# A change to a kernel

A Trainium2 kernel in Tile for eight cores. Each change is traced through the code before it is run; then its result is given, and at the end why.

## The inputs

From the reference program:

~~~python
kernel_name = 'mk_prb_d1_jaxref_r8_8adad0'
~~~

The reference program's inputs, by name, type and shape, before any split over the cores:

~~~text
L0_attn_x: bfloat16 [2, 1024, 256]
L0_attn_Wq_sem: bfloat16 [256, 512]
L0_attn_Wk_sem: bfloat16 [256, 128]
L0_attn_Wq_geo: bfloat16 [256, 512]
L0_attn_Wk_geo: bfloat16 [256, 128]
L0_attn_Wv: bfloat16 [256, 256]
L0_attn_Wo: bfloat16 [1024, 256]
L0_attn_logit_scale: bfloat16 [16]
L0_ffn_router_w: bfloat16 [16, 256]
L0_ffn_expert_bias: bfloat16 [16]
L0_ffn_gate_proj: bfloat16 [16, 256, 224]
L0_ffn_up_proj: bfloat16 [16, 256, 224]
L0_ffn_down_proj: bfloat16 [16, 224, 256]
~~~

## The kernel

This version passes the check below.

~~~python
import numpy as np
import ml_dtypes
from concourse import mybir, bass
BF = mybir.dt.bfloat16
F32 = mybir.dt.float32
AF = mybir.ActivationFunctionType
ALU = mybir.AluOpType
AX = mybir.AxisListType
NEG = -1.0e9
def input_shard_spec():
    return {"L0_attn_x": ("core_a", None, None)}
def _tables():
    p = np.arange(128)
    ident = np.eye(128, dtype=np.float32)
    ind = np.zeros((128, 2, 7), np.float32)
    for t in range(128):
        ind[t, 0, t // 32] = 1 / 64
    for t in range(96):
        ind[t, 1, 4 + t // 32] = 1 / 64
    selg = np.zeros((128, 4, 128), np.float32)
    for hh in range(2):
        for half in range(2):
            for m in range(128):
                selg[half * 64 + (2 * hh + m // 64) * 16 + m % 16, hh * 2 + half, m] = 1
    ms = (np.arange(4)[None] == p[:, None] // 32).astype(np.float32)
    mg = (np.arange(8)[None] == p[:, None] // 16).astype(np.float32)
    mv = np.zeros((128, 4, 8), np.float32)
    for pl in range(4):
        for q in range(128):
            mv[q, pl, 2 * pl + q // 64] = 1
    st1 = np.concatenate([ident, ind.reshape(128, -1), ms, mg], axis=1)
    rep = lambda a, n: np.repeat(a.reshape(128, -1), n, axis=1)
    st2 = np.concatenate([selg.reshape(128, -1), rep(ms, 32), rep(mg, 32), rep(ms, 15), rep(mg, 15), rep(mv, 15)], axis=1)
    inv = 10000.0 ** (-np.arange(16) * 2 / 32.0)
    cs, dm, dynf = [], [], []
    for c in range(4):
        pos0 = 224 * c + np.arange(128)
        pos1 = np.concatenate([224 * c + 128 + np.arange(96), 896 + 32 * c + np.arange(32)])
        pos = np.concatenate([pos0, pos1, 896 + np.arange(128)]).astype(np.float64)
        ang = inv[p % 16][:, None] * pos[None]
        mS = np.full((128, 2, 15), NEG, np.float32)
        vis = np.ones((128, 2), np.float32)
        corr = np.ones((128, 2), np.float32)
        for tt, ps in enumerate((pos0, pos1)):
            for t in range(128):
                for j in range(14):
                    if 64 * j + 63 <= ps[t]:
                        mS[t, tt, j] = 0
                if ps[t] < 63:
                    vis[t, tt] = 0
                    corr[t, tt] = 15.0 / 142.0
        corr[96:, 1] = 0
        mL = np.zeros((128, 143), np.float32)
        mL[:, 14] = NEG
        for r in range(128):
            q = 32 * c + r % 32
            mL[r, 15 + q + 1:] = NEG
        cs.append(np.concatenate([np.cos(ang), np.sin(ang)], axis=1))
        dm.append(np.concatenate([mS.reshape(128, -1), mL], axis=1))
        dynf.append(np.concatenate([vis, corr], axis=1))
    b = ml_dtypes.bfloat16
    return st1.astype(b), st2.astype(b), np.stack(cs).astype(b), np.stack(dm).astype(b), np.stack(dynf).astype(np.float32)
def kernel(tc, ins, outs):
    with (
        tc.sbuf_pool(name="sb", bufs=1) as sb,
        tc.sbuf_pool(name="wk", bufs=3) as wk,
        tc.psum_pool(name="pacc", bufs=1) as pacc,
        tc.psum_pool(name="pgu", bufs=2) as pgu,
        tc.psum_pool(name="pat", bufs=3) as pat,
    ):
        rx = sb.tile([128, 3, 8, 7], BF, name="rx")
        yall = [sb.tile([128, 8, 256], BF, name=f"yall{t}") for t in range(2)]
        with tc.collective(
            replica_groups=[list(range(8))], shared_outs=[rx[:], yall[0][:], yall[1][:]], sems=3
        ) as cc, tc.manual_schedule():
            _body(tc, ins, outs, cc, rx, yall, sb, wk, pacc, pgu, pat)
def _body(tc, ins, outs, cc, rx, yall, sb, wk, pacc, pgu, pat):
    nc = tc.nc
    x = ins["L0_attn_x"]
    names = ("st1", "st2", "cs", "dm", "dynf")
    tabs = dict(zip(names, _tables()))
    T = {n: nc.inline_tensor(a, name="tab_" + n) for n, a in tabs.items()}
    xa = sb.tile([128, 3, 256], BF, name="xa")
    st1 = sb.tile([128, 154], BF, name="st1")
    st2 = sb.tile([128, tabs["st2"].shape[1]], BF, name="st2")
    cst = sb.tile([128, 768], BF, name="cst")
    dm = sb.tile([128, 173], BF, name="dm")
    dynf = sb.tile([128, 4], F32, name="dynf")
    wqs = sb.tile([128, 2, 512], BF, name="wqs")
    wqg = sb.tile([128, 2, 512], BF, name="wqg")
    wks = sb.tile([128, 2, 128], BF, name="wks")
    wkg = sb.tile([128, 2, 128], BF, name="wkg")
    wv = sb.tile([128, 2, 256], BF, name="wv")
    wo = sb.tile([128, 8, 256], BF, name="wo")
    wr = sb.tile([16, 256], BF, name="wr")
    biasb = sb.tile([128, 16], BF, name="biasb")
    lsb = sb.tile([128, 16], BF, name="lsb")
    W = [[sb.tile([128, 2, 4, 224], BF, name=f"w{a}{g}") for g in range(4)] for a in range(2)]
    stg = [[sb.tile([128, 4, 2, 224], BF, name=f"stg{a}{g}") for g in range(4)] for a in range(2)]
    wd = sb.tile([128, 4, 7, 256], BF, name="wd")
    kview = lambda n: ins[n][:, :].rearrange("(p k) n -> p k n", k=2)
    nc.sync.dma_start(out=xa[:, 2], in_=x[0, 896:1024, :])
    nc.scalar.dma_start(out=st1[:], in_=T["st1"][:, :])
    pid = nc.sync.partition_id()
    c224 = nc.sync.snap((pid & 3) * 224)
    nc.scalar.dma_start(out=wkg[:], in_=kview("L0_attn_Wk_geo"))
    nc.sync.dma_start(out=xa[:, 0], in_=x[0, bass.ds(c224, 128), :])
    apid = nc.scalar.partition_id()
    a224 = nc.scalar.snap((apid & 3) * 224)
    c32 = nc.sync.snap((pid & 3) * 32)
    nc.sync.dma_start(out=xa[96:128, 1], in_=x[0, bass.ds(c32 + 896, 32), :])
    nc.scalar.dma_start(out=xa[0:96, 1], in_=x[0, bass.ds(a224 + 128, 96), :])
    nc.sync.dma_start(out=wqg[:], in_=kview("L0_attn_Wq_geo"))
    c = nc.sync.snap(pid & 3)
    dyn = lambda t: t[bass.ds(c, 1), :, :].rearrange("o p n -> p (o n)")
    nc.sync.dma_start(out=wr[:], in_=ins["L0_ffn_router_w"][:, :])
    nc.sync.dma_start(out=cst[:], in_=dyn(T["cs"]))
    def load_gu(g):
        for a, n in enumerate(("L0_ffn_gate_proj", "L0_ffn_up_proj")):
            nc.sync.dma_start(
                out=stg[a][g][:].rearrange("p e k i -> p e (k i)"),
                in_=ins[n][4 * g:4 * g + 4].rearrange("e (p k) i -> p e (k i)", k=2))
    def load_d(g):
        nc.sync.dma_start(
            out=wd[:, g].rearrange("p k d -> p (k d)"),
            in_=ins["L0_ffn_down_proj"][4 * g:4 * g + 4].rearrange("e i d -> (e i d)").rearrange("(p f) -> p f", p=128))
    def relay(eng, a, g):
        eng.tensor_copy(out=W[a][g][:], in_=stg[a][g][:].rearrange("p e k i -> p k e i"))
    nc.sync.dma_start(out=biasb[:], in_=ins["L0_ffn_expert_bias"][:].unsqueeze(0).to_broadcast([128, 16]))
    load_gu(0)
    nc.sync.dma_start(out=wqs[:], in_=kview("L0_attn_Wq_sem"))
    nc.sync.dma_start(out=lsb[:], in_=ins["L0_attn_logit_scale"][:].unsqueeze(0).to_broadcast([128, 16]))
    nc.sync.dma_start(out=wv[:], in_=kview("L0_attn_Wv"))
    nc.sync.dma_start(out=wks[:], in_=kview("L0_attn_Wk_sem"))
    load_d(0)
    ident = st1[:, 0:128]
    ms = st1[:, 142:146]
    mg = st1[:, 146:154]
    ind = st1[:, 128:142].rearrange("p (a b) -> p a b", a=2)
    o = 0
    cut = []
    for n in (512, 128, 256, 60, 120, 480):
        cut.append(st2[:, o:o + n])
        o += n
    selg = cut[0].rearrange("p (a b) -> p a b", a=4)
    mqs, mqg, mks, mkg = cut[1:5]
    mvx = cut[5].rearrange("p (a b) -> p a b", a=4)
    cos = cst[:, 0:384]
    sin = cst[:, 384:768]
    mS = dm[:, 0:30].rearrange("p (a b) -> p a b", a=2)
    mL = dm[:, 30:173]
    vis = dynf[:, 0:2]
    corr = dynf[:, 2:4]
    def at(shape, dt, name):
        return pat.tile(shape, dt, name=name, tag="at")
    ones = sb.tile([128, 256], BF, name="ones")
    mhalf = sb.tile([128, 1], F32, name="mhalf")
    movX = sb.tile([128, 2, 143], BF, name="movX")
    movG = sb.tile([128, 143], BF, name="movG")
    OT = sb.tile([128, 8, 128], BF, name="OT")
    warm = sb.tile([128, 1], F32, name="warm")
    nc.vector.memset(ones[:], 1.0)
    nc.gpsimd.memset(mhalf[:], -0.5)
    nc.vector.memset(movG[:, 14:15], 0.0)
    nc.scalar.activation(out=warm[:], in_=ones[:, 0:1], func=AF.Exp)
    dpid = nc.vector.partition_id()
    boff = nc.vector.snap((dpid & 4) * 7)
    def warm_pe(n):
        pw = at([128, 256], F32, "pwarm")
        for i in range(n):
            nc.tensor.matmul(pw[:], lhsT=ones[:, 0:128], rhs=ones[:], start=True, stop=True)
    warm_pe(15)
    lnrs = sb.tile([128, 1], F32, name="lnrs")
    nc.gpsimd.memset(lnrs[:], float(-0.5 * np.log(32.0)))
    st = sb.tile([128, 3, 6], F32, name="st")
    mvr = sb.tile([128, 3, 2], F32, name="mvr")
    ve = sb.tile([128, 3], F32, name="ve")
    rstd = sb.tile([128, 3], F32, name="rstd")
    negm = sb.tile([128, 3], F32, name="negm")
    xn = sb.tile([128, 3, 256], BF, name="xn")
    def stats(t):
        nc.vector.bn_stats(out=st[:, t], in_=xa[:, t])
        nc.vector.bn_aggr(out=mvr[:, t], in_=st[:, t])
        nc.vector.tensor_scalar(out=ve[:, t:t + 1], in0=mvr[:, t, 1:2], scalar1=1e-5, scalar2=None, op0=ALU.add)
        nc.gpsimd.tensor_tensor(out=rstd[:, t:t + 1], in0=ve[:, t:t + 1], in1=mhalf[:], op=ALU.pow)
        nc.vector.tensor_scalar(out=negm[:, t:t + 1], in0=mvr[:, t, 0:1], scalar1=-1.0, scalar2=None, op0=ALU.mult)
    def norm(t):
        nc.vector.tensor_scalar(out=xn[:, t], in0=xa[:, t], scalar1=negm[:, t:t + 1], scalar2=rstd[:, t:t + 1], op0=ALU.add, op1=ALU.mult)
    wkA = sb.tile([128, 2, 2, 4, 16], BF, name="wkA")
    wkB = sb.tile([128, 2, 2, 4, 16], BF, name="wkB")
    wqP = sb.tile([128, 2, 2, 16, 16], BF, name="wqP")
    stats(2)
    norm(2)
    stats(0)
    stats(1)
    norm(0)
    norm(1)
    for kc in range(2):
        src = wkg[:, kc].rearrange("p (v h f) -> p h v f", v=4, h=2)
        nc.scalar.copy(out=wkA[:, kc], in_=src)
        nc.scalar.mul(out=wkB[:, kc, 0], in_=src[:, 1], mul=-1.0)
        nc.scalar.copy(out=wkB[:, kc, 1], in_=src[:, 0])
    for kc in range(2):
        nc.gpsimd.tensor_copy(out=wqP[:, kc], in_=wqg[:, kc].rearrange("p (v h f) -> p h v f", v=16, h=2))
    pxl = at([128, 2, 128], BF, "pxl")
    for kc in range(2):
        nc.tensor.transpose(pxl[:, kc], xn[:, 2, kc::2], ident)
    nc.scalar.copy(out=movX[:, :, 15:143], in_=pxl[:])
    warm_pe(4)
    xT = sb.tile([128, 2, 256], BF, name="xT")
    pxT = at([128, 2, 256], BF, "pxT")
    for t in range(2):
        for kc in range(2):
            nc.tensor.transpose(pxT[:, kc, 128 * t:128 * t + 128], xa[:, t, kc::2], ident)
    nc.scalar.copy(out=xT[:], in_=pxT[:])
    pwr = at([128, 2, 16], BF, "pwr")
    for kc in range(2):
        nc.tensor.transpose(pwr[:, kc], wr[:, kc::2], ident[0:16, 0:16])
    wrT = sb.tile([128, 2, 16], BF, name="wrT")
    nc.scalar.copy(out=wrT[:], in_=pwr[:])
    xnT = sb.tile([128, 2, 256], BF, name="xnT")
    pxn = at([128, 2, 256], BF, "pxn")
    for t in range(2):
        for kc in range(2):
            nc.tensor.transpose(pxn[:, kc, 128 * t:128 * t + 128], xn[:, t, kc::2], ident)
    nc.scalar.copy(out=xnT[:, 0], in_=pxn[:, 0])
    nc.vector.tensor_copy(out=xnT[:, 1], in_=pxn[:, 1])
    plg = at([128, 3, 16], F32, "plg")
    for t in range(2):
        for kc in range(2):
            nc.tensor.matmul(plg[:, t], lhsT=xT[:, kc, 128 * t:128 * t + 128], rhs=wrT[:, kc], start=(kc == 0), stop=(kc == 1))
    for kc in range(2):
        nc.tensor.matmul(plg[:, 2], lhsT=ones[:, 0:128], rhs=wrT[:, kc], start=(kc == 0), stop=(kc == 1))
    pay = sb.tile([128, 3, 7], BF, name="pay")
    pp = at([128, 2, 8], F32, "pp")
    for kc in range(2):
        for t in range(2):
            nc.tensor.matmul(pp[:, kc, 0:7], lhsT=xn[:, t, kc::2], rhs=ind[:, t], start=(t == 0), stop=(t == 1))
        nc.tensor.matmul(pp[:, kc, 7:8], lhsT=xn[:, 2, kc::2], rhs=ones[:, 0:1], start=True, stop=True)
    nc.scalar.copy(out=pay[:, 0:2], in_=pp[:, :, 0:7])
    nc.scalar.copy(out=movX[:, :, 14], in_=pp[:, :, 7])
    pkA = at([128, 384], F32, "pkA")
    pkB = at([128, 384], F32, "pkB")
    for w, ps in ((wkA, pkA), (wkB, pkB)):
        wf = [w[:, kc].rearrange("p a b f -> p (a b f)") for kc in range(2)]
        for kc in range(2):
            nc.tensor.matmul(ps[:, 0:256], lhsT=wf[kc], rhs=xnT[:, kc], start=(kc == 0), stop=(kc == 1))
        for kc in range(2):
            nc.tensor.matmul(ps[:, 256:384], lhsT=wf[kc], rhs=movX[:, kc, 15:143], start=(kc == 0), stop=(kc == 1))
    cs = sb.tile([128, 16], F32, name="csum")
    nc.vector.tensor_copy(out=cs[:], in_=plg[:, 2])
    lg = sb.tile([128, 2, 16], F32, name="lg")
    mx8 = sb.tile([128, 2, 8], F32, name="mx8")
    for t in range(2):
        nc.vector.scalar_tensor_tensor(out=lg[:, t], in0=cs[:], scalar=negm[:, t:t + 1], in1=plg[:, t], op0=ALU.mult, op1=ALU.add)
    for t in range(2):
        nc.vector.scalar_tensor_tensor(out=lg[:, t], in0=lg[:, t], scalar=rstd[:, t:t + 1], in1=biasb[:], op0=ALU.mult, op1=ALU.add)
    for t in range(2):
        nc.vector.max(out=mx8[:, t], in_=lg[:, t])
    ngt = sb.tile([128, 2, 16], F32, name="ngt")
    keep = sb.tile([128, 2, 16], F32, name="keep")
    nc.vector.tensor_tensor(out=ngt[:], in0=lg[:], in1=mx8[:, :, 0:1].to_broadcast([128, 2, 16]), op=ALU.subtract)
    nc.vector.tensor_tensor(out=keep[:], in0=lg[:], in1=mx8[:, :, 3:4].to_broadcast([128, 2, 16]), op=ALU.is_ge)
    ew = sb.tile([128, 2, 16], F32, name="ew")
    nc.scalar.activation(out=ew[:], in_=ngt[:], func=AF.Exp)
    sc = sb.tile([128, 16], F32, name="sc")
    nc.scalar.activation(out=sc[:], in_=lsb[:], func=AF.Exp, bias=lnrs[:])
    scs = sb.tile([128, 4], F32, name="scs")
    scg = sb.tile([128, 2], F32, name="scg")
    tmps = sb.tile([128, 2, 16], F32, name="tmps")
    def d_scale():
        v4 = tmps[:, 0].rearrange("p (a b) -> p a b", a=4)
        v2 = tmps[:, 1].rearrange("p (a b) -> p a b", a=2)
        nc.vector.tensor_tensor(out=v4, in0=sc[:].rearrange("p (a b) -> p a b", a=4), in1=ms.unsqueeze(1).to_broadcast([128, 4, 4]), op=ALU.mult)
        nc.vector.tensor_tensor(out=v2, in0=sc[:].rearrange("p (a b) -> p a b", a=2), in1=mg.unsqueeze(1).to_broadcast([128, 2, 8]), op=ALU.mult)
        nc.vector.tensor_reduce(out=scs[:], in_=v4, axis=AX.X, op=ALU.add)
        nc.vector.tensor_reduce(out=scg[:], in_=v2, axis=AX.X, op=ALU.add)
    ka = wk.tile([128, 384], F32, name="ka")
    kb = wk.tile([128, 384], F32, name="kb")
    kr = wk.tile([128, 224], F32, name="kr")
    krs = wk.tile([128, 7], F32, name="krs")
    nc.vector.tensor_tensor(out=ka[:], in0=pkA[:], in1=cos, op=ALU.mult)
    nc.vector.tensor_tensor(out=kb[:], in0=pkB[:], in1=sin, op=ALU.mult)
    nc.vector.tensor_tensor(out=kr[:], in0=ka[:, 0:224], in1=kb[:, 0:224], op=ALU.add)
    nc.vector.tensor_reduce(out=krs[:], in_=kr[:].rearrange("p (a b) -> p a b", a=7), axis=AX.X, op=ALU.add)
    nc.vector.tensor_scalar(out=pay[:, 2], in0=krs[:], scalar1=1.0 / 64, scalar2=None, op0=ALU.mult)
    cc.remote_dma_broadcast_einops(rx[:], pay[:], remote_sem=cc.sems[0], repeat="R p k f -> S p k R f")
    cc.wait_inc(cc.sems[0], 16, acquire=[rx[:]])
    for a in range(2):
        nc.gpsimd.memset(stg[a][1][:, 0, 0, 0:1], 0.0)
    nc.gpsimd.memset(dynf[:, 0:1], 0.0)
    nc.gpsimd.memset(OT[:], 0.0)
    nc.vector.tensor_tensor(out=ew[:], in0=ew[:], in1=keep[:], op=ALU.mult)
    wsum = sb.tile([128, 2], F32, name="wsum")
    nc.vector.tensor_reduce(out=wsum[:], in_=ew[:], axis=AX.X, op=ALU.add)
    nc.vector.reciprocal(out=wsum[:], in_=wsum[:])
    wx = sb.tile([128, 2, 16, 32], BF, name="wx")
    nc.vector.tensor_scalar(out=wx[:, 0], in0=ew[:, 0].unsqueeze(2).to_broadcast([128, 16, 32]), scalar1=wsum[:, 0:1], scalar2=None, op0=ALU.mult)
    nc.scalar.activation(out=wx[:, 1], in_=ew[:, 1].unsqueeze(2).to_broadcast([128, 16, 32]), func=AF.Copy, scale=wsum[:, 1:2])
    nc.vector.tensor_tensor(out=movG[:, 15:143], in0=ka[:, 256:384], in1=kb[:, 256:384], op=ALU.add)
    relay(nc.vector, 0, 0)
    relay(nc.vector, 1, 0)
    QS = sb.tile([128, 4, 256], BF, name="QS")
    QX = sb.tile([128, 2, 2, 256], BF, name="QX")
    for half in range(2):
        pq = at([128, 2, 256], F32, "pq")
        for hh in range(2):
            for kc in range(2):
                nc.tensor.matmul(pq[:, hh], lhsT=wqP[:, kc, half, 8 * hh:8 * hh + 8].rearrange("p a f -> p (a f)"), rhs=xnT[:, kc], start=(kc == 0), stop=(kc == 1))
        nc.scalar.copy(out=QX[:, half], in_=pq[:])
    pwb = at([128, 4, 256], BF, "pwb")
    wb = sb.tile([128, 4, 256], BF, name="wb")
    for g in range(4):
        for t in range(2):
            nc.tensor.transpose(pwb[:, g, 128 * t:128 * t + 128], wx[:, t, 4 * g:4 * g + 4].rearrange("p a b -> p (a b)"), ident)
    nc.scalar.copy(out=wb[:, 0:2], in_=pwb[:, 0:2])
    nc.vector.tensor_copy(out=wb[:, 2:4], in_=pwb[:, 2:4])
    for a in range(2):
        pq = at([128, 2, 256], F32, "pq")
        for g in range(2):
            for kc in range(2):
                nc.tensor.matmul(pq[:, g], lhsT=wqs[:, kc, (2 * a + g) * 128:(2 * a + g + 1) * 128], rhs=xnT[:, kc], start=(kc == 0), stop=(kc == 1))
        nc.scalar.copy(out=QS[:, 2 * a:2 * a + 2], in_=pq[:])
    qc = wk.tile([128, 4, 256], BF, name="qc")
    qs = wk.tile([128, 4, 256], BF, name="qs")
    QX4 = QX[:].rearrange("p a b n -> p (a b) n")
    QG = sb.tile([128, 2, 2, 256], BF, name="QG")
    def d_qrope1():
        nc.vector.tensor_tensor(out=qc[:], in0=QX4, in1=cos[:, 0:256].unsqueeze(1).to_broadcast([128, 4, 256]), op=ALU.mult)
    def d_qrope2():
        nc.vector.tensor_tensor(out=qs[:], in0=QX4, in1=sin[:, 0:256].unsqueeze(1).to_broadcast([128, 4, 256]), op=ALU.mult)
    def d_qrope3():
        nc.vector.tensor_tensor(out=QG[:, 0], in0=qc[:, 0:2], in1=qs[:, 2:4], op=ALU.subtract)
        nc.vector.tensor_tensor(out=QG[:, 1], in0=qc[:, 2:4], in1=qs[:, 0:2], op=ALU.add)
    wksR = sb.tile([128, 2, 4, 4, 32], BF, name="wksR")
    wvR = sb.tile([128, 2, 4, 2, 64], BF, name="wvR")
    def p_repk():
        for kc in range(2):
            nc.gpsimd.tensor_copy(out=wksR[:, kc], in_=wks[:, kc].rearrange("p (g d) -> p g d", g=4).unsqueeze(2).to_broadcast([128, 4, 4, 32]))
    def p_repv():
        for kc in range(2):
            nc.gpsimd.tensor_copy(out=wvR[:, kc], in_=wv[:, kc].rearrange("p (g d) -> p g d", g=4).unsqueeze(2).to_broadcast([128, 4, 2, 64]))
    acc = pacc.tile([128, 2, 256], F32, name="acc")
    first = [True]
    def accum(tt, lhsT, rhs, last=False):
        nc.tensor.matmul(acc[:, tt], lhsT=lhsT, rhs=rhs, start=first[0], stop=last, skip_group_check=True)
        first[0] = False
    qmS = sb.tile([128, 4, 4, 32], BF, name="qmS")
    qmG = sb.tile([128, 2, 2, 8, 32], BF, name="qmG")
    KsR = sb.tile([128, 4, 143], BF, name="KsR")
    KgR = sb.tile([128, 4, 143], BF, name="KgR")
    VR = sb.tile([128, 4, 15], BF, name="VR")
    VL = sb.tile([128, 4, 2, 64], BF, name="VL")
    VrT = sb.tile([15, 4, 128], BF, name="VrT")
    Kbs = sb.tile([128, 4, 4, 15], BF, name="Kbs")
    Kbg = sb.tile([128, 4, 8, 15], BF, name="Kbg")
    Vbd = sb.tile([128, 8, 8, 15], BF, name="Vbd")
    VWo = sb.tile([120, 2, 256], BF, name="VWo")
    PT = sb.tile([120, 2, 256], BF, name="PT")
    P = sb.tile([128, 32, 15], BF, name="P")
    def d_qmS():
        nc.vector.tensor_tensor(
            out=qmS[:], in0=QS[:, :, 224:256].unsqueeze(2).to_broadcast([128, 4, 4, 32]),
            in1=mqs.rearrange("p (a b) -> p a b", a=4).unsqueeze(1).to_broadcast([128, 4, 4, 32]), op=ALU.mult)
    def d_qmG():
        for hh in range(2):
            nc.vector.tensor_tensor(
                out=qmG[:, hh], in0=QG[:, :, hh, 224:256].unsqueeze(2).to_broadcast([128, 2, 8, 32]),
                in1=mqg.rearrange("p (a b) -> p a b", a=8).unsqueeze(1).to_broadcast([128, 2, 8, 32]), op=ALU.mult)
    def s_vl():
        pv = at([128, 4, 64], F32, "pv")
        for kc in range(2):
            nc.tensor.matmul(pv[:].rearrange("p a b -> p (a b)"), lhsT=movX[:, kc, 15:143], rhs=wv[:, kc], start=(kc == 0), stop=(kc == 1))
        nc.scalar.copy(out=VL[:], in_=pv[:].unsqueeze(2).to_broadcast([128, 4, 2, 64]))
    def d_pool():
        rxv = rx[:].rearrange("p k r f -> p k (r f)")[:, :, bass.ds(boff, 28)].rearrange("p k (j two) -> p k j two", two=2)
        nc.vector.tensor_tensor(out=movX[:, :, 0:14], in0=rxv[:, 0:2, :, 0], in1=rxv[:, 0:2, :, 1], op=ALU.add)
        nc.vector.tensor_tensor(out=movG[:, 0:14], in0=rxv[:, 2, :, 0], in1=rxv[:, 2, :, 1], op=ALU.add)
    def s_k(a):
        ps = at([128, 2, 143], F32, "pk")
        for g in range(2):
            for kc in range(2):
                nc.tensor.matmul(ps[:, g], lhsT=wksR[:, kc, 2 * a + g].rearrange("p a b -> p (a b)"), rhs=movX[:, kc], start=(kc == 0), stop=(kc == 1))
        for g in range(2):
            nc.scalar.mul(out=KsR[:, 2 * a + g], in_=ps[:, g], mul=scs[:, 2 * a + g:2 * a + g + 1])
    def s_kg(a):
        ps = at([128, 2, 143], F32, "pk")
        for g in range(2):
            nc.tensor.matmul(ps[:, g], lhsT=selg[:, 2 * a + g], rhs=movG[:], start=True, stop=True)
        nc.vector.tensor_scalar(out=KgR[:, 2 * a:2 * a + 2], in0=ps[:], scalar1=scg[:, a:a + 1], scalar2=None, op0=ALU.mult)
    def s_v():
        ps = at([128, 4, 15], F32, "pvr")
        for g in range(4):
            for kc in range(2):
                nc.tensor.matmul(ps[:, g], lhsT=wvR[:, kc, g].rearrange("p a b -> p (a b)"), rhs=movX[:, kc, 0:15], start=(kc == 0), stop=(kc == 1))
        nc.scalar.copy(out=VR[:], in_=ps[:])
    def s_vT():
        pt = at([15, 4, 128], BF, "pvt")
        for g in range(4):
            nc.tensor.transpose(pt[:, g], VR[:, g], ident)
        nc.scalar.copy(out=VrT[:], in_=pt[:])
    def d_bd():
        nc.vector.tensor_tensor(out=Kbs[:], in0=KsR[:, :, 0:15].unsqueeze(2).to_broadcast([128, 4, 4, 15]),
                                in1=mks.rearrange("p (a b) -> p a b", a=4).unsqueeze(1).to_broadcast([128, 4, 4, 15]), op=ALU.mult)
        nc.vector.tensor_tensor(out=Kbg[:], in0=KgR[:, :, 0:15].unsqueeze(2).to_broadcast([128, 4, 8, 15]),
                                in1=mkg.rearrange("p (a b) -> p a b", a=8).unsqueeze(1).to_broadcast([128, 4, 8, 15]), op=ALU.mult)
    def d_vbd():
        for g in range(4):
            nc.vector.tensor_tensor(out=Vbd[:, 2 * g:2 * g + 2], in0=VR[:, g].unsqueeze(1).unsqueeze(1).to_broadcast([128, 2, 8, 15]),
                                    in1=mvx[:, 2 * (g % 2):2 * (g % 2) + 2].rearrange("p a (h j) -> p a h j", j=15), op=ALU.mult)
    def s_vwo():
        ps = at([128, 2, 256], F32, "pvw")
        for hh in range(2):
            for pl in range(4):
                nc.tensor.matmul(ps[0:120, hh], lhsT=Vbd[:, 4 * hh + pl].rearrange("p a b -> p (a b)"), rhs=wo[:, 4 * hh + pl], start=(pl == 0), stop=(pl == 3))
        nc.scalar.copy(out=VWo[:], in_=ps[0:120])
    keepS = {}
    def s_S():
        ps = at([128, 2, 240], F32, "pS")
        keepS["pS"] = ps
        for tt in range(2):
            tk = slice(128 * tt, 128 * tt + 128)
            nc.tensor.matmul(ps[:, tt], lhsT=ident, rhs=mS[:, tt].unsqueeze(1).to_broadcast([128, 16, 15]), start=True, stop=False, skip_group_check=True)
            for g in range(4):
                nc.tensor.matmul(ps[:, tt, 60 * g:60 * g + 60], lhsT=QS[:, g, tk], rhs=Kbs[:, g].rearrange("p a b -> p (a b)"), start=False, stop=False, skip_group_check=True)
            for hh in range(2):
                for half in range(2):
                    nc.tensor.matmul(ps[:, tt, 120 * hh:120 * hh + 120], lhsT=QG[:, half, hh, tk], rhs=Kbg[:, 2 * hh + half].rearrange("p a b -> p (a b)"), start=False, stop=(half == 1), skip_group_check=True)
    th = lambda ap: ap.rearrange("p (t h) -> p t h", t=2)
    nmx = sb.tile([128, 32], F32, name="nmx")
    E = sb.tile([128, 32, 15], F32, name="E")
    Eb = sb.tile([128, 32, 15], BF, name="Eb")
    sm = sb.tile([128, 32], F32, name="sm")
    def d_S1():
        S3 = keepS["pS"][:].rearrange("p t (h j) -> p (t h) j", j=15)
        nc.vector.tensor_reduce(out=nmx[:], in_=S3, axis=AX.X, op=ALU.max, negate=True)
        nc.vector.tensor_tensor(out=th(nmx[:]), in0=th(nmx[:]), in1=vis.unsqueeze(2).to_broadcast([128, 2, 16]), op=ALU.mult)
        for tt in range(2):
            hs_ = slice(16 * tt, 16 * tt + 16)
            nc.vector.scalar_tensor_tensor(out=E[:, hs_], in0=S3[:, hs_], scalar=vis[:, tt:tt + 1], in1=nmx[:, hs_].unsqueeze(2).to_broadcast([128, 16, 15]), op0=ALU.mult, op1=ALU.add)
    def a_S():
        nc.scalar.activation(out=Eb[:], in_=E[:], func=AF.Exp)
    def d_S2():
        nc.vector.tensor_reduce(out=sm[:], in_=Eb[:], axis=AX.X, op=ALU.add)
        nc.vector.reciprocal(out=sm[:], in_=sm[:])
        nc.vector.tensor_tensor(out=th(sm[:]), in0=th(sm[:]), in1=corr.unsqueeze(2).to_broadcast([128, 2, 16]), op=ALU.mult)
        nc.vector.tensor_tensor(out=P[:], in0=Eb[:], in1=sm[:].unsqueeze(2).to_broadcast([128, 32, 15]), op=ALU.mult)
    def s_PT():
        pt = at([120, 2, 2, 128], BF, "pPT")
        for tt in range(2):
            for hh in range(2):
                nc.tensor.transpose(pt[:, hh, tt], P[:, 16 * tt + 8 * hh:16 * tt + 8 * hh + 8].rearrange("p a b -> p (a b)"), ident)
        nc.scalar.copy(out=PT[:], in_=pt[:].rearrange("p a b n -> p a (b n)"))
    def s_att(tt):
        for hh in range(2):
            accum(tt, PT[:, hh, 128 * tt:128 * tt + 128], VWo[:, hh])
    El = sb.tile([128, 4, 143], BF, name="El")
    Pl = sb.tile([128, 4, 143], BF, name="Pl")
    lsum = sb.tile([128, 4], F32, name="lsum")
    lmx = sb.tile([128, 4], F32, name="lmx")
    def s_loc(a):
        ps = at([128, 2, 143], F32, "pSl")
        keepS[a] = ps
        for s in range(2):
            g = 2 * a + s
            nc.tensor.matmul(ps[:, s], lhsT=ident, rhs=mL, start=True, stop=False)
            nc.tensor.matmul(ps[:, s], lhsT=qmS[:, g].rearrange("p a b -> p (a b)"), rhs=KsR[:, g], start=False, stop=False)
            for half in range(2):
                nc.tensor.matmul(ps[:, s], lhsT=qmG[:, a, half, 4 * s:4 * s + 4].rearrange("p a b -> p (a b)"), rhs=KgR[:, 2 * a + half], start=False, stop=(half == 1))
    def d_lmax(a):
        nc.vector.tensor_reduce(out=lmx[:, 2 * a:2 * a + 2], in_=keepS[a][:], axis=AX.X, op=ALU.max, negate=True)
    def a_loc(a):
        for s in range(2):
            g = 2 * a + s
            nc.scalar.activation(out=El[:, g], in_=keepS[a][:, s], func=AF.Exp, bias=lmx[:, g:g + 1], scale=1.0, accum_out=lsum[:, g:g + 1])
    def d_lnorm():
        nc.vector.reciprocal(out=lsum[:], in_=lsum[:])
        for g in range(4):
            nc.vector.tensor_scalar(out=Pl[:, g], in0=El[:, g], scalar1=lsum[:, g:g + 1], scalar2=None, op0=ALU.mult)
    PlT = sb.tile([128, 4, 128], BF, name="PlT")
    PrT = sb.tile([15, 4, 128], BF, name="PrT")
    def s_lT():
        pt = at([128, 2, 4, 128], BF, "plT")
        for g in range(4):
            nc.tensor.transpose(pt[:, 0, g], Pl[:, g, 15:143], ident)
        for g in range(4):
            nc.tensor.transpose(pt[0:15, 1, g], Pl[:, g, 0:15], ident)
        nc.scalar.copy(out=PlT[:], in_=pt[:, 0])
        nc.scalar.copy(out=PrT[:], in_=pt[0:15, 1])
    def s_lO():
        ps = at([128, 4, 128], F32, "plO")
        keepS["lO"] = ps
        for g in range(4):
            nc.tensor.matmul(ps[:, g], lhsT=VL[:, g].rearrange("p a b -> p (a b)"), rhs=PlT[:, g], start=True, stop=False)
            nc.tensor.matmul(ps[:, g], lhsT=VrT[:, g], rhs=PrT[:, g], start=False, stop=True)
    def d_lO():
        ps = keepS["lO"]
        for hpar in range(2):
            rows = slice(64 * hpar, 64 * hpar + 64)
            nc.vector.tensor_copy(
                out=OT[rows, :, 96:128],
                in_=ps[rows].rearrange("p g (l two q) -> p (g l) two q", two=2, q=32)[:, :, hpar])
    def s_lWo():
        for hp in range(8):
            accum(1, OT[:, hp], wo[:, hp])
    def act(u):
        chunks, t0, tn = u
        pg = pgu.tile([128, 512], F32, name="pg", tag="pg")
        pu = pgu.tile([128, 512], F32, name="pu", tag="pu")
        n = len(chunks)
        v3 = lambda ap: ap[:, 0:n * tn].rearrange("p (j n) -> p j n", n=tn)
        for a, ps in enumerate((pg, pu)):
            for j, (g, k) in enumerate(chunks):
                for kc in range(2):
                    nc.tensor.matmul(ps[:, j * tn:(j + 1) * tn], lhsT=W[a][g][:, kc].rearrange("p e i -> p (e i)")[:, k::7], rhs=xnT[:, kc, t0:t0 + tn], start=(kc == 0), stop=(kc == 1))
        s = wk.tile([128, 512], BF, name="s_act", tag="s_act")
        nc.scalar.activation(out=s[:, 0:n * tn], in_=pg[:, 0:n * tn], func=AF.Silu)
        t = wk.tile([128, 512], BF, name="t_act", tag="t_act")
        nc.vector.tensor_tensor(out=t[:, 0:n * tn], in0=pu[:, 0:n * tn], in1=s[:, 0:n * tn], op=ALU.mult)
        h = wk.tile([128, 512], BF, name="h_act", tag="h_act")
        gs = [g for g, k in chunks]
        if gs[0] == gs[-1]:
            wbv = wb[:, gs[0], t0:t0 + tn].unsqueeze(1).to_broadcast([128, n, tn])
        else:
            assert n == 2
            wbv = wb[:, gs[0]:gs[1] + 1, t0:t0 + tn]
        nc.vector.tensor_tensor(out=v3(h), in0=v3(t), in1=wbv, op=ALU.mult)
        return h
    def down(u, h, last=False):
        chunks, t0, tn = u
        for j, (g, k) in enumerate(chunks):
            for q in range(tn // 128):
                tt = t0 // 128 + q
                accum(tt, h[:, j * tn + 128 * q:j * tn + 128 * q + 128], wd[:, g, k], last=(last and j == len(chunks) - 1))
    units = []
    early = [(g, k) for g in range(2) for k in range(7)]
    for i in range(7):
        units.append((early[2 * i:2 * i + 2], 0, 256))
    for tt in range(2):
        for g in (2, 3):
            units.append(([(g, k) for k in range(4)], 128 * tt, 128))
            units.append(([(g, k) for k in range(4, 7)], 128 * tt, 128))
    y = [sb.tile([128, 256], BF, name=f"y{t}") for t in range(2)]
    def finish(tt):
        nc.vector.tensor_tensor(out=y[tt][:], in0=acc[:, tt], in1=xa[:, tt], op=ALU.add)
        cc.remote_dma_broadcast_einops(yall[tt][:], y[tt][:], remote_sem=cc.sems[1 + tt], repeat="R p f -> S p R f")
        cc.wait_inc(cc.sems[1 + tt], 16, acquire=[yall[tt][:]])
        yv = yall[tt]
        out = outs[0]
        for b in range(2):
            ob = out[b, 0:896, :].rearrange("(c q) d -> q c d", q=224)
            if tt == 0:
                nc.sync.dma_start(out=ob[0:128], in_=yv[:, 4 * b:4 * b + 4])
            else:
                nc.sync.dma_start(out=ob[128:224], in_=yv[0:96, 4 * b:4 * b + 4])
                nc.scalar.dma_start(out=out[b, 896:1024, :].rearrange("(c q) d -> q c d", q=32), in_=yv[96:128, 4 * b:4 * b + 4])
    nc.sync.dma_start(out=dynf[:], in_=dyn(T["dynf"]))
    nc.sync.dma_start(out=dm[:], in_=dyn(T["dm"]))
    nc.sync.dma_start(out=st2[:], in_=T["st2"][:, :])
    load_gu(1)
    load_d(1)
    nc.sync.dma_start(out=wo[:], in_=ins["L0_attn_Wo"][:, :].rearrange("(h p) d -> p h d", p=128))
    load_gu(2)
    load_d(2)
    load_gu(3)
    load_d(3)
    def relay_p(g):
        return lambda: (relay(nc.gpsimd, 0, g), relay(nc.gpsimd, 1, g))
    steps = {
        0: [s_vl, p_repk, p_repv, relay_p(1), d_scale],
        1: [d_qrope1, d_qrope2, relay_p(2)],
        2: [d_qrope3, d_qmS, d_qmG, d_pool, relay_p(3)],
        3: [lambda: s_k(0), lambda: s_k(1), s_v, lambda: s_kg(0), lambda: s_kg(1), d_bd],
        4: [s_S, s_vT, d_vbd, d_S1],
        5: [lambda: s_loc(0), lambda: s_loc(1), lambda: d_lmax(0), lambda: d_lmax(1), a_S, lambda: a_loc(0), lambda: a_loc(1), d_S2],
        6: [s_vwo, d_lnorm],
        8: [s_PT, s_lT],
        9: [s_lO, d_lO],
        10: [lambda: s_att(0)],
        13: [lambda: s_att(1)],
        14: [s_lWo],
    }
    hs = {}
    for i, u in enumerate(units):
        hs[i] = act(u)
        for f in steps.get(i, []):
            f()
        if i >= 1:
            down(units[i - 1], hs.pop(i - 1))
        if i == 11:
            finish(0)
    down(units[-1], hs.pop(len(units) - 1), last=True)
    finish(1)
~~~

## The check

Each version is built for the chip and then run in the instruction-level simulator with its race detector on. The run must end, and the outputs must be finite and agree with the reference within bounds. A version can fail by a data race, a semaphore race, a deadlock, NaN or inf, wrong values, a read of memory that it has not written, or a refusal by the build. The simulator fills memory that was never written with NaN and refuses most reads of bytes that still belong to an earlier tile. Tile gives a tile its slot at its first write; tiles of one tag take their slots in the order in which the code first writes them, while other ready work may be reordered; a deadlock over slots is found when the kernel is built.

## Change 1, to the kernel above

~~~diff
--- before.py
+++ after.py
@@ -63,7 +63,7 @@
 def kernel(tc, ins, outs):
     with (
         tc.sbuf_pool(name="sb", bufs=1) as sb,
-        tc.sbuf_pool(name="wk", bufs=3) as wk,
+        tc.sbuf_pool(name="wk", bufs=4) as wk,
         tc.psum_pool(name="pacc", bufs=1) as pacc,
         tc.psum_pool(name="pgu", bufs=2) as pgu,
         tc.psum_pool(name="pat", bufs=3) as pat,
@@ -99,17 +99,17 @@
     stg = [[sb.tile([128, 4, 2, 224], BF, name=f"stg{a}{g}") for g in range(4)] for a in range(2)]
     wd = sb.tile([128, 4, 7, 256], BF, name="wd")
     kview = lambda n: ins[n][:, :].rearrange("(p k) n -> p k n", k=2)
-    nc.sync.dma_start(out=xa[:, 2], in_=x[0, 896:1024, :])
-    nc.scalar.dma_start(out=st1[:], in_=T["st1"][:, :])
     pid = nc.sync.partition_id()
     c224 = nc.sync.snap((pid & 3) * 224)
-    nc.scalar.dma_start(out=wkg[:], in_=kview("L0_attn_Wk_geo"))
-    nc.sync.dma_start(out=xa[:, 0], in_=x[0, bass.ds(c224, 128), :])
     apid = nc.scalar.partition_id()
     a224 = nc.scalar.snap((apid & 3) * 224)
+    nc.sync.dma_start(out=xa[:, 0], in_=x[0, bass.ds(c224, 128), :])
+    nc.scalar.dma_start(out=xa[0:96, 1], in_=x[0, bass.ds(a224 + 128, 96), :])
     c32 = nc.sync.snap((pid & 3) * 32)
     nc.sync.dma_start(out=xa[96:128, 1], in_=x[0, bass.ds(c32 + 896, 32), :])
-    nc.scalar.dma_start(out=xa[0:96, 1], in_=x[0, bass.ds(a224 + 128, 96), :])
+    nc.scalar.dma_start(out=st1[:], in_=T["st1"][:, :])
+    nc.sync.dma_start(out=xa[:, 2], in_=x[0, 896:1024, :])
+    nc.scalar.dma_start(out=wkg[:], in_=kview("L0_attn_Wk_geo"))
     nc.sync.dma_start(out=wqg[:], in_=kview("L0_attn_Wq_geo"))
     c = nc.sync.snap(pid & 3)
     dyn = lambda t: t[bass.ds(c, 1), :, :].rearrange("o p n -> p (o n)")
@@ -130,9 +130,11 @@
     load_gu(0)
     nc.sync.dma_start(out=wqs[:], in_=kview("L0_attn_Wq_sem"))
     nc.sync.dma_start(out=lsb[:], in_=ins["L0_attn_logit_scale"][:].unsqueeze(0).to_broadcast([128, 16]))
+    load_d(0)
     nc.sync.dma_start(out=wv[:], in_=kview("L0_attn_Wv"))
     nc.sync.dma_start(out=wks[:], in_=kview("L0_attn_Wk_sem"))
-    load_d(0)
+    nc.sync.dma_start(out=dynf[:], in_=dyn(T["dynf"]))
+    nc.sync.dma_start(out=dm[:], in_=dyn(T["dm"]))
     ident = st1[:, 0:128]
     ms = st1[:, 142:146]
     mg = st1[:, 146:154]
@@ -161,6 +163,7 @@
     warm = sb.tile([128, 1], F32, name="warm")
     nc.vector.memset(ones[:], 1.0)
     nc.gpsimd.memset(mhalf[:], -0.5)
+    nc.gpsimd.memset(OT[:], 0.0)
     nc.vector.memset(movG[:, 14:15], 0.0)
     nc.scalar.activation(out=warm[:], in_=ones[:, 0:1], func=AF.Exp)
     dpid = nc.vector.partition_id()
@@ -169,7 +172,7 @@
         pw = at([128, 256], F32, "pwarm")
         for i in range(n):
             nc.tensor.matmul(pw[:], lhsT=ones[:, 0:128], rhs=ones[:], start=True, stop=True)
-    warm_pe(15)
+    warm_pe(14)
     lnrs = sb.tile([128, 1], F32, name="lnrs")
     nc.gpsimd.memset(lnrs[:], float(-0.5 * np.log(32.0)))
     st = sb.tile([128, 3, 6], F32, name="st")
@@ -189,30 +192,25 @@
     wkA = sb.tile([128, 2, 2, 4, 16], BF, name="wkA")
     wkB = sb.tile([128, 2, 2, 4, 16], BF, name="wkB")
     wqP = sb.tile([128, 2, 2, 16, 16], BF, name="wqP")
-    stats(2)
-    norm(2)
-    stats(0)
-    stats(1)
-    norm(0)
-    norm(1)
+    for t in range(3):
+        stats(t)
+    for t in range(3):
+        norm(t)
+    for kc in range(2):
+        nc.gpsimd.tensor_copy(out=wqP[:, kc], in_=wqg[:, kc].rearrange("p (v h f) -> p h v f", v=16, h=2))
+    relay(nc.gpsimd, 0, 0)
+    xT = sb.tile([128, 2, 256], BF, name="xT")
+    pxT = at([128, 2, 256], BF, "pxT")
+    for t in range(2):
+        for kc in range(2):
+            nc.tensor.transpose(pxT[:, kc, 128 * t:128 * t + 128], xa[:, t, kc::2], ident)
+    nc.scalar.copy(out=xT[:], in_=pxT[:])
     for kc in range(2):
         src = wkg[:, kc].rearrange("p (v h f) -> p h v f", v=4, h=2)
         nc.scalar.copy(out=wkA[:, kc], in_=src)
         nc.scalar.mul(out=wkB[:, kc, 0], in_=src[:, 1], mul=-1.0)
         nc.scalar.copy(out=wkB[:, kc, 1], in_=src[:, 0])
-    for kc in range(2):
-        nc.gpsimd.tensor_copy(out=wqP[:, kc], in_=wqg[:, kc].rearrange("p (v h f) -> p h v f", v=16, h=2))
-    pxl = at([128, 2, 128], BF, "pxl")
-    for kc in range(2):
-        nc.tensor.transpose(pxl[:, kc], xn[:, 2, kc::2], ident)
-    nc.scalar.copy(out=movX[:, :, 15:143], in_=pxl[:])
-    warm_pe(4)
-    xT = sb.tile([128, 2, 256], BF, name="xT")
-    pxT = at([128, 2, 256], BF, "pxT")
-    for t in range(2):
-        for kc in range(2):
-            nc.tensor.transpose(pxT[:, kc, 128 * t:128 * t + 128], xa[:, t, kc::2], ident)
-    nc.scalar.copy(out=xT[:], in_=pxT[:])
+    warm_pe(3)
     pwr = at([128, 2, 16], BF, "pwr")
     for kc in range(2):
         nc.tensor.transpose(pwr[:, kc], wr[:, kc::2], ident[0:16, 0:16])
@@ -239,14 +237,24 @@
         nc.tensor.matmul(pp[:, kc, 7:8], lhsT=xn[:, 2, kc::2], rhs=ones[:, 0:1], start=True, stop=True)
     nc.scalar.copy(out=pay[:, 0:2], in_=pp[:, :, 0:7])
     nc.scalar.copy(out=movX[:, :, 14], in_=pp[:, :, 7])
-    pkA = at([128, 384], F32, "pkA")
-    pkB = at([128, 384], F32, "pkB")
-    for w, ps in ((wkA, pkA), (wkB, pkB)):
-        wf = [w[:, kc].rearrange("p a b f -> p (a b f)") for kc in range(2)]
-        for kc in range(2):
-            nc.tensor.matmul(ps[:, 0:256], lhsT=wf[kc], rhs=xnT[:, kc], start=(kc == 0), stop=(kc == 1))
-        for kc in range(2):
-            nc.tensor.matmul(ps[:, 256:384], lhsT=wf[kc], rhs=movX[:, kc, 15:143], start=(kc == 0), stop=(kc == 1))
+    wkf = [[w[:, kc].rearrange("p a b f -> p (a b f)") for kc in range(2)] for w in (wkA, wkB)]
+    pk = at([128, 2, 256], F32, "pkAB")
+    for a in range(2):
+        for kc in range(2):
+            nc.tensor.matmul(pk[:, a], lhsT=wkf[a][kc], rhs=xnT[:, kc], start=(kc == 0), stop=(kc == 1))
+    def s_kloc():
+        pxl = at([128, 2, 128], BF, "pxl")
+        for kc in range(2):
+            nc.tensor.transpose(pxl[:, kc], xn[:, 2, kc::2], ident)
+        nc.scalar.copy(out=movX[:, :, 15:143], in_=pxl[:])
+    def s_kloc2():
+        ps = at([128, 2, 128], F32, "pkL")
+        for a in range(2):
+            for kc in range(2):
+                nc.tensor.matmul(ps[:, a], lhsT=wkf[a][kc], rhs=movX[:, kc, 15:143], start=(kc == 0), stop=(kc == 1))
+        kl = wk.tile([128, 2, 128], F32, name="kl")
+        nc.vector.tensor_tensor(out=kl[:], in0=ps[:], in1=cst[:].rearrange("p (a n) -> p a n", a=2)[:, :, 256:384], op=ALU.mult)
+        nc.vector.tensor_tensor(out=movG[:, 15:143], in0=kl[:, 0], in1=kl[:, 1], op=ALU.add)
     cs = sb.tile([128, 16], F32, name="csum")
     nc.vector.tensor_copy(out=cs[:], in_=plg[:, 2])
     lg = sb.tile([128, 2, 16], F32, name="lg")
@@ -275,31 +283,21 @@
         nc.vector.tensor_tensor(out=v2, in0=sc[:].rearrange("p (a b) -> p a b", a=2), in1=mg.unsqueeze(1).to_broadcast([128, 2, 8]), op=ALU.mult)
         nc.vector.tensor_reduce(out=scs[:], in_=v4, axis=AX.X, op=ALU.add)
         nc.vector.tensor_reduce(out=scg[:], in_=v2, axis=AX.X, op=ALU.add)
-    ka = wk.tile([128, 384], F32, name="ka")
-    kb = wk.tile([128, 384], F32, name="kb")
-    kr = wk.tile([128, 224], F32, name="kr")
+    ka = wk.tile([128, 2, 224], F32, name="ka")
     krs = wk.tile([128, 7], F32, name="krs")
-    nc.vector.tensor_tensor(out=ka[:], in0=pkA[:], in1=cos, op=ALU.mult)
-    nc.vector.tensor_tensor(out=kb[:], in0=pkB[:], in1=sin, op=ALU.mult)
-    nc.vector.tensor_tensor(out=kr[:], in0=ka[:, 0:224], in1=kb[:, 0:224], op=ALU.add)
-    nc.vector.tensor_reduce(out=krs[:], in_=kr[:].rearrange("p (a b) -> p a b", a=7), axis=AX.X, op=ALU.add)
+    nc.vector.tensor_tensor(out=ka[:], in0=pk[:, :, 0:224], in1=cst[:].rearrange("p (a n) -> p a n", a=2)[:, :, 0:224], op=ALU.mult)
+    nc.vector.tensor_reduce(out=krs[:], in_=ka[:].rearrange("p two (a b) -> p a two b", a=7), axis=AX.XY, op=ALU.add)
     nc.vector.tensor_scalar(out=pay[:, 2], in0=krs[:], scalar1=1.0 / 64, scalar2=None, op0=ALU.mult)
     cc.remote_dma_broadcast_einops(rx[:], pay[:], remote_sem=cc.sems[0], repeat="R p k f -> S p k R f")
     cc.wait_inc(cc.sems[0], 16, acquire=[rx[:]])
-    for a in range(2):
-        nc.gpsimd.memset(stg[a][1][:, 0, 0, 0:1], 0.0)
-    nc.gpsimd.memset(dynf[:, 0:1], 0.0)
-    nc.gpsimd.memset(OT[:], 0.0)
+    nc.vector.memset(stg[1][1][:, 0, 0, 0:1], 0.0)
     nc.vector.tensor_tensor(out=ew[:], in0=ew[:], in1=keep[:], op=ALU.mult)
     wsum = sb.tile([128, 2], F32, name="wsum")
     nc.vector.tensor_reduce(out=wsum[:], in_=ew[:], axis=AX.X, op=ALU.add)
     nc.vector.reciprocal(out=wsum[:], in_=wsum[:])
+    relay(nc.vector, 1, 0)
     wx = sb.tile([128, 2, 16, 32], BF, name="wx")
     nc.vector.tensor_scalar(out=wx[:, 0], in0=ew[:, 0].unsqueeze(2).to_broadcast([128, 16, 32]), scalar1=wsum[:, 0:1], scalar2=None, op0=ALU.mult)
-    nc.scalar.activation(out=wx[:, 1], in_=ew[:, 1].unsqueeze(2).to_broadcast([128, 16, 32]), func=AF.Copy, scale=wsum[:, 1:2])
-    nc.vector.tensor_tensor(out=movG[:, 15:143], in0=ka[:, 256:384], in1=kb[:, 256:384], op=ALU.add)
-    relay(nc.vector, 0, 0)
-    relay(nc.vector, 1, 0)
     QS = sb.tile([128, 4, 256], BF, name="QS")
     QX = sb.tile([128, 2, 2, 256], BF, name="QX")
     for half in range(2):
@@ -308,14 +306,16 @@
             for kc in range(2):
                 nc.tensor.matmul(pq[:, hh], lhsT=wqP[:, kc, half, 8 * hh:8 * hh + 8].rearrange("p a f -> p (a f)"), rhs=xnT[:, kc], start=(kc == 0), stop=(kc == 1))
         nc.scalar.copy(out=QX[:, half], in_=pq[:])
-    pwb = at([128, 4, 256], BF, "pwb")
+    nc.scalar.activation(out=wx[:, 1], in_=ew[:, 1].unsqueeze(2).to_broadcast([128, 16, 32]), func=AF.Copy, scale=wsum[:, 1:2])
     wb = sb.tile([128, 4, 256], BF, name="wb")
-    for g in range(4):
-        for t in range(2):
-            nc.tensor.transpose(pwb[:, g, 128 * t:128 * t + 128], wx[:, t, 4 * g:4 * g + 4].rearrange("p a b -> p (a b)"), ident)
-    nc.scalar.copy(out=wb[:, 0:2], in_=pwb[:, 0:2])
-    nc.vector.tensor_copy(out=wb[:, 2:4], in_=pwb[:, 2:4])
-    for a in range(2):
+    def s_wb():
+        pwb = at([128, 4, 256], BF, "pwb")
+        for g in range(4):
+            for t in range(2):
+                nc.tensor.transpose(pwb[:, g, 128 * t:128 * t + 128], wx[:, t, 4 * g:4 * g + 4].rearrange("p a b -> p (a b)"), ident)
+        nc.vector.tensor_copy(out=wb[:, 0:2], in_=pwb[:, 0:2])
+        nc.scalar.copy(out=wb[:, 2:4], in_=pwb[:, 2:4])
+    def s_qsem(a):
         pq = at([128, 2, 256], F32, "pq")
         for g in range(2):
             for kc in range(2):
@@ -503,8 +503,9 @@
     def s_lWo():
         for hp in range(8):
             accum(1, OT[:, hp], wo[:, hp])
-    def act(u):
-        chunks, t0, tn = u
+    hs = {}
+    def act(u_id):
+        chunks, t0, tn = units[u_id]
         pg = pgu.tile([128, 512], F32, name="pg", tag="pg")
         pu = pgu.tile([128, 512], F32, name="pu", tag="pu")
         n = len(chunks)
@@ -513,6 +514,7 @@
             for j, (g, k) in enumerate(chunks):
                 for kc in range(2):
                     nc.tensor.matmul(ps[:, j * tn:(j + 1) * tn], lhsT=W[a][g][:, kc].rearrange("p e i -> p (e i)")[:, k::7], rhs=xnT[:, kc, t0:t0 + tn], start=(kc == 0), stop=(kc == 1))
+        yield
         s = wk.tile([128, 512], BF, name="s_act", tag="s_act")
         nc.scalar.activation(out=s[:, 0:n * tn], in_=pg[:, 0:n * tn], func=AF.Silu)
         t = wk.tile([128, 512], BF, name="t_act", tag="t_act")
@@ -525,7 +527,7 @@
             assert n == 2
             wbv = wb[:, gs[0]:gs[1] + 1, t0:t0 + tn]
         nc.vector.tensor_tensor(out=v3(h), in0=v3(t), in1=wbv, op=ALU.mult)
-        return h
+        hs[u_id] = h
     def down(u, h, last=False):
         chunks, t0, tn = u
         for j, (g, k) in enumerate(chunks):
@@ -554,40 +556,40 @@
             else:
                 nc.sync.dma_start(out=ob[128:224], in_=yv[0:96, 4 * b:4 * b + 4])
                 nc.scalar.dma_start(out=out[b, 896:1024, :].rearrange("(c q) d -> q c d", q=32), in_=yv[96:128, 4 * b:4 * b + 4])
-    nc.sync.dma_start(out=dynf[:], in_=dyn(T["dynf"]))
-    nc.sync.dma_start(out=dm[:], in_=dyn(T["dm"]))
+    load_gu(1)
     nc.sync.dma_start(out=st2[:], in_=T["st2"][:, :])
-    load_gu(1)
     load_d(1)
     nc.sync.dma_start(out=wo[:], in_=ins["L0_attn_Wo"][:, :].rearrange("(h p) d -> p h d", p=128))
     load_gu(2)
     load_d(2)
     load_gu(3)
     load_d(3)
+    steps = {
+        0: [s_wb, lambda: s_qsem(0), lambda: s_qsem(1), s_kloc, p_repk, p_repv, d_scale],
+        1: [s_kloc2, s_vl, d_qrope1, d_qrope2, lambda: relay_p(1)],
+        2: [d_pool, lambda: s_k(0), lambda: s_k(1), s_v, d_qrope3, lambda: s_kg(0), lambda: s_kg(1), lambda: relay_p(2)],
+        3: [d_bd, d_qmS, d_qmG, s_S, s_vT, d_S1, lambda: relay_p(3)],
+        4: [lambda: s_loc(0), lambda: s_loc(1), lambda: d_lmax(0), lambda: d_lmax(1), a_S, lambda: a_loc(0), lambda: a_loc(1), d_S2, d_vbd],
+        5: [s_vwo, d_lnorm],
+        7: [s_PT, s_lT],
+        8: [s_lO, d_lO],
+        9: [lambda: s_att(0)],
+        13: [lambda: s_att(1), s_lWo],
+    }
     def relay_p(g):
-        return lambda: (relay(nc.gpsimd, 0, g), relay(nc.gpsimd, 1, g))
-    steps = {
-        0: [s_vl, p_repk, p_repv, relay_p(1), d_scale],
-        1: [d_qrope1, d_qrope2, relay_p(2)],
-        2: [d_qrope3, d_qmS, d_qmG, d_pool, relay_p(3)],
-        3: [lambda: s_k(0), lambda: s_k(1), s_v, lambda: s_kg(0), lambda: s_kg(1), d_bd],
-        4: [s_S, s_vT, d_vbd, d_S1],
-        5: [lambda: s_loc(0), lambda: s_loc(1), lambda: d_lmax(0), lambda: d_lmax(1), a_S, lambda: a_loc(0), lambda: a_loc(1), d_S2],
-        6: [s_vwo, d_lnorm],
-        8: [s_PT, s_lT],
-        9: [s_lO, d_lO],
-        10: [lambda: s_att(0)],
-        13: [lambda: s_att(1)],
-        14: [s_lWo],
-    }
-    hs = {}
-    for i, u in enumerate(units):
-        hs[i] = act(u)
+        relay(nc.gpsimd, 0, g)
+        relay(nc.gpsimd, 1, g)
+    LAG = 2
+    n = len(units)
+    for i in range(n):
+        for _ in act(i):
+            pass
         for f in steps.get(i, []):
             f()
-        if i >= 1:
-            down(units[i - 1], hs.pop(i - 1))
-        if i == 11:
+        if i >= LAG:
+            down(units[i - LAG], hs.pop(i - LAG))
+        if i == 10 + LAG:
             finish(0)
-    down(units[-1], hs.pop(len(units) - 1), last=True)
+    for i in range(n - LAG, n):
+        down(units[i], hs.pop(i), last=(i == n - 1))
     finish(1)
~~~

### Trace

1. Hunks in diff order, without judgement.
- `wk` pool: `bufs=3` becomes `bufs=4`.
- Opening DMAs: `xa`, `st1`, `wkg` loads reordered; `load_d(0)` moves before `wv`; `dynf` and `dm` loads move up from the tail.
- `OT` memset moves to the top on gpsimd; `warm_pe(15)` becomes 14 and 4 becomes 3.
- Stats and norms run in the order 0, 1, 2; `wqP` copies come earlier; `relay(nc.gpsimd, 0, 0)` is added; the `pxl` block leaves the main line.
- `pkA`/`pkB` become one `pk` [128,2,256] F32, tag "at"; new `s_kloc` and `s_kloc2` (tiles `pxl`, `pkL`, `kl`) write `movX` and `movG`.
- `ka` is [128,2,224]; `kb` and `kr` are gone; the reduce uses `AX.XY`. The `dynf` and `stg[0][1]` memsets go; the `stg[1][1]` memset moves to vector. `relay(nc.vector, 1, 0)` moves up.
- `pwb`/`wb` become `s_wb`; the semantic queries become `s_qsem(a)`.
- `act` becomes a generator over `u_id` storing `hs[u_id]`.
- Tail: loads reordered, new `steps`, `relay_p` as a plain function, `LAG = 2`.

2. Space. `wk` per slot was ka 1536 + kb 1536 + kr 896 + krs 32 padded + qc 2048 + qs 2048 + three act tiles 3072 = 11168 bytes, times 3 = 33504. It is now ka 1792 + krs 32 + kl 1024 + qc and qs 4096 + 3072 = 10016, times 4 = 40064. The growth is under 7 KiB. The big `sb` items are W 28672, stg 28672, wd 14336 and yall 8192; the rest are at most a few KiB each, and the sum is below the roughly 208 KiB that the Trainium skill gives as usable. PSUM: `acc` 1 bank, `pg` and `pu` 2 each, "at" 3, making 8. Closed.

3. Opening DMAs. Each of `xa[:, 0]`, `xa[0:96, 1]`, `xa[96:128, 1]` and `xa[:, 2]` is still loaded before `stats`. `c224`, `a224` and `c32` are snapped before use, and `c` before the `dynf` and `dm` loads. The removed `nc.gpsimd.memset(dynf[:, 0:1], 0.0)` preceded the old late load; the early load writes all four columns. Closed.

4. `stg[1][1]` memset. Vector writes element 0 and the later `load_gu(1)` overwrites it; Tile tracks that write-after-write. `stg[0][1]` needs no memset, since the DMA writes it whole. The three `cc.wait_inc` lines and their sems are unchanged. Closed.

5. Local keys. Does anything read `movX[:, :, 15:143]` before `s_kloc`? Readers are `s_kloc2` and `s_vl` (step 1) and `s_k` (step 2); `s_kloc` is in step 0. `movG[:, 15:143]` is written in step 1, columns 0:14 by `d_pool` in step 2, column 14 by memset; `s_kg` reads later in step 2. Closed in order.

6. The new reduce. `ka` viewed as p, 7, 2, 32 reduced over XY gives [128,7], matching `krs`. It sums cos times A and sin times B, with the minus sign already in `wkB`. `in0=pk[:, :, 0:224]` is one PSUM input with one SBUF input, which is legal on VectorE. `pk` is 2 x 256 x 4 = 2048 bytes, one bank; the second `start` in that bank clears bits after the first group is finished, so nothing is lost.

7. "at" slots. Up to `pk`, the live tiles are `plg`, `pp` and `pk`, three slots. `plg` is last read by the vector `lg` operations, and `pp` by the scalar copies, both ahead of the first `pq` copy. In step 3 `pS` lives across `pvt`; in step 4 the two `pSl` tiles are live and `pS` has been read by `d_S1`. No more than three are needed. Closed.

8. `relay_p` is defined after `steps`, but `lambda: relay_p(1)` looks it up at call time, when the function exists. W[a][1] is relayed in step 1; the first reader is unit 3, chunks (0,6),(1,0). W[.][2] is in step 2, W[.][3] in step 3, before units 7 to 14. Closed.

9. `LAG`. Trips 0 and 1 do no `down`; trip 2 does `down(units[0])` with the first `start`. At i = 12, `down(units[10])` ends the tt 0 units, then `finish(0)`; `s_att(0)` ran at 9. The last two are 13 and 14. At most h_{i-2}, h_{i-1} and h_i live, with four slots. `s_lWo` at 13 precedes the final `down`. Closed.

10. `wb`: who writes it before the first read? Its only writers are in `s_wb`: `nc.vector.tensor_copy(out=wb[:, 0:2], in_=pwb[:, 0:2])` and `nc.scalar.copy(out=wb[:, 2:4], in_=pwb[:, 2:4])`. `s_wb` is called only from `steps[0]`. The loop is `for _ in act(i): pass` and then `for f in steps.get(i, []): f()`.

11. Trip i = 0 by hand. `act(0)` emits the `pg` and `pu` matmuls and reaches `yield`. Might the loop run the steps at that yield? The loop body is `pass`, so the generator resumes at once. It emits Silu into `s`, then `t`, then h. For unit 0 the chunks are (0,0),(0,1), t0 = 0, tn = 256, so `gs[0] == gs[-1]` and `wbv = wb[:, 0, 0:256].unsqueeze(1).to_broadcast([128, 2, 256])`. The line `nc.vector.tensor_tensor(out=v3(h), in0=v3(t), in1=wbv, op=ALU.mult)` is issued. Only after the generator ends does `s_wb` run.

12. Could scheduling put the write first? In program order this read precedes every write of `wb`, so no read-after-write edge exists; the tracked edge runs the other way, `s_wb`'s copy after the read. The region is also under `tc.manual_schedule()`, and both that multiply and the copy of `wb[:, 0:2]` are on the vector queue in that order. In the old code `wb` was filled before the loop; no memset or DMA replaces it. The read therefore meets bytes never written under the name `wb`, a tile that has not even received its slot by a first write. If let through, NaN would flow into h, `acc` and both outputs.

13. Weighing. The unwritten `wb` read by unit 0 is certain on every schedule and comes before any output. Units 1 onward read `wb` after `s_wb` and are sound. Data races, semaphores, space and slots closed above. The forecast is a read of memory never written. A remaining doubt is only whether the builder names the slotless read in another form.

Verdict before the run: it reads memory that it has not written, or goes out of bounds (chance of passing: 3 in 100).

### Result

The version read memory that it had not written, or went out of bounds.

~~~text
concourse.bass_interp.WorkerFailure: Worker process crashed during simulation: 1 (exit code 1), 2 (exit code 1), 3 (exit code 1), 4 (exit code 1), 5 (exit code 1), 6 (exit code 1), 7 (exit code 1), 8 (exit code 1)
Worker 1 raised RuntimeError: Attempt to read data for sbuf tensor wb_335 (id: 77) accessed memory that's uninitialized
(The other workers' errors are in this exception's `raised`, and on stderr.)
~~~

## Trying a fix

Steps 10 to 12 of the trace found this fault. Worker 1's sbuf tensor `wb_335` (id 77) is the tile `wb`, read through `wbv` in trip 0 before `s_wb`. The steps have to run at the generator's `yield`, ahead of that multiply, instead of `pass`.

~~~diff
--- before.py
+++ after.py
@@ -584,7 +584,6 @@
     for i in range(n):
         for _ in act(i):
-            pass
-        for f in steps.get(i, []):
-            f()
+            for f in steps.get(i, []):
+                f()
         if i >= LAG:
             down(units[i - LAG], hs.pop(i - LAG))
~~~

`act` has one `yield`, so every step still runs once, and `s_wb` fills all four groups of `wb` before unit 0's multiply. While the steps run, `pg` and `pu` stay live, but no step takes a slot of theirs, and the three "at" slots see the same order as before. W[a][g] is still relayed before its first unit. What remains is a second fault hidden by the early stop, in values or in a race; none shows in the code. Chance of passing: 87 in 100.

The patched version passed the check.

The run confirms that the steps, run at the `yield`, fill `wb` before unit 0's multiply; the patched version was not run on a chip. The patch cures the fault and keeps the change's generator and `LAG`. It gives up one order: in all trips, not only trip 0, the steps are now queued ahead of that trip's Silu and products. Calling `s_wb` before the loop would be the narrower place.

## Why change 1 failed

The rule: in straight code Tile by itself makes a read wait only for writes that the code issues before it, with or without `tc.manual_schedule()`. The original kernel met this by filling `wb` before the unit loop.

A chip's result would be wrong too: the copy of `wb[:, 0:2]` is queued behind the multiply on VectorE, a strict FIFO in the Trainium skill, so unit 0 would be weighted by leftover bytes. Not run.

The trace in hindsight. Steps 10, 11 and 12 decided it, and their argument holds. Two slips do not touch the verdict: step 4 counts three `cc.wait_inc` lines where the code has two, one of them reached twice through `finish`, and step 12 speaks of both outputs where the kernel writes only `outs[0]`. The recounts hold: 11168 × 3 = 33504 and 10016 × 4 = 40064 bytes for `wk`; 15 units, with unit 3 holding (0,6),(1,0); `finish(0)` at i = 12 after `down(units[10])`. The result settles the doubt left in step 13: the kernel built, and the read was refused in simulation, by tensor name. The pass of the patched version shows that the early stop hid no second fault that this check finds.

To carry over. When a helper becomes a generator and the fill of one of its operands moves into a step list, follow the driving loop at each `yield`: a loop whose body is `pass` resumes at once, so steps called after it cannot feed the generator's second half.
